# A change to a kernel

A Trainium2 kernel in raw Bass. Each change is traced through the code before it is run; then its result is given, and at the end why.

## The inputs

From the reference program:

~~~python
kernel_name = 'mk_pixart_seq_d2_seqx_r4_7b0447'
~~~

The reference program's inputs, by name, type and shape:

~~~text
x: float32 [8, 112, 256]
ctx_1024: float32 [8, 375, 256]
cond_1024: float32 [8, 256]
L0_xcond_Wq: float32 [256, 256]
L0_xcond_bq: float32 [256]
L0_xcond_Wkv: float32 [256, 512]
L0_xcond_bkv: float32 [512]
L0_xcond_Wp: float32 [256, 256]
L0_xcond_bp: float32 [256]
L0_xcond_Wss_q: float32 [256, 512]
L0_xcond_bss_q: float32 [512]
L0_xcond_Wss_kv: float32 [256, 512]
L0_xcond_bss_kv: float32 [512]
L1_xcond_ada_w: float32 [256, 1536]
L1_xcond_ada_b: float32 [1536]
L1_xcond_qkv_w: float32 [256, 768]
L1_xcond_qkv_b: float32 [768]
L1_xcond_self_o_w: float32 [256, 256]
L1_xcond_self_o_b: float32 [256]
L1_xcond_norm2_g: float32 [256]
L1_xcond_norm2_b: float32 [256]
L1_xcond_q_w: float32 [256, 256]
L1_xcond_q_b: float32 [256]
L1_xcond_kv_w: float32 [256, 512]
L1_xcond_kv_b: float32 [512]
L1_xcond_cross_o_w: float32 [256, 256]
L1_xcond_cross_o_b: float32 [256]
L1_xcond_mlp_w1: float32 [256, 1024]
L1_xcond_mlp_b1: float32 [1024]
L1_xcond_mlp_w2: float32 [1024, 256]
L1_xcond_mlp_b2: float32 [256]
~~~

## The kernel

This version passes the check below. Parts that the changes do not touch are left out, as marked.

~~~python
from contextlib import ExitStack
import numpy as np
import concourse.bass as bass
from concourse import mybir
F32 = mybir.dt.float32
BF16 = mybir.dt.bfloat16
ALU = mybir.AluOpType
ACT = mybir.ActivationFunctionType
AX_X = mybir.AxisListType.X
P = 128
B, T, L, C = 8, 112, 375, 256
H, D = 16, 16
CH = C // P
HC = P // D
# ... lines 15 to 18 left out
SCALE = float(D) ** -0.5
TERMS_K = [0, 1, 0, 1, 2, 0]
TERMS_Q = [0, 0, 1, 1, 0, 2]
NTERM = len(TERMS_K)
WIDE = B * T + P - T
QUAD = 4
DEEP = NTERM * D
# ... lines 26 to 28 left out
def wait(eng, sem, count):
    if isinstance(count, int) and count <= 0:
        return
    eng.wait_ge(sem, count)
def wait_all(eng, pairs):
    for sem, count in pairs:
        eng.wait_ge(sem, count)
class Parts:
    def __init__(self, tensor, vector, scalar, gpsimd, sync, **more):
        self.tensor, self.vector, self.scalar, self.gpsimd, self.sync = tensor, vector, scalar, gpsimd, sync
        self.more = more
class Room:
    def __init__(self, space):
        self.space, self.at = space, 0
# ... lines 43 to 65 left out
def allocate(nc, ctx, dram):
    sh = Shared()
    def sb(name, shape, dt=F32):
        return ctx.enter_context(nc.sbuf_tensor(name, shape, dt))
    sh.dram = dram
    sh.bank = [ctx.enter_context(nc.psum_tensor(f"bank{i}", [P, 512], F32)) for i in range(8)]
    sh.ident = sb("ident", [P, P])
    sh.ident_bf = sb("ident_bf", [P, P], BF16)
    sh.x = sb("x_tokens", [T, B, C])
    sh.ctx = sb("ctx_tokens", [P, B, NT, C])
    sh.ctx_mean = sb("ctx_mean", [P, B, NT])
    sh.ctx_rstd = sb("ctx_rstd", [P, B, NT])
    sh.silu_t = sb("silu_t", [P, CH, B])
    sh.mod = sb("mod", [P, len(MODS), CH, B])
    gates = [sb(f"gate{g}", [P, B * C]) for g in range(2)]
    sh.gate_space = gates
    sh.gate = [g[0:T, :].rearrange("t (b c) -> t b c", c=C) for g in gates]
    sh.wq0 = sb("wq0", [P, CH, C])
    sh.wkv0 = sb("wkv0", [P, CH, 2 * C])
    sh.wo0 = sb("wo0", [P, CH, C])
    sh.wqkv1 = sb("wqkv1", [P, CH, 3 * C])
    sh.wo1 = sb("wo1", [P, CH, C])
    sh.wq2 = sb("wq2", [P, CH, C])
    sh.wkv2 = sb("wkv2", [P, CH, 2 * C])
    sh.wo2 = sb("wo2", [P, CH, C])
    sh.bcol = sb("bias_columns", [P, 8, CH])
    sh.bhid = sb("bias_hidden", [P, HID // P])
    sh.brow = sb("bias_rows", [P, 7, C])
    sh.q_all = sb("q_stack_all", [AUG, H, WIDE], BF16)
    k_space = sb("k_stack_all", [P, H, WIDE], BF16)
    sh.k_all = k_space[0:AUG]
    mod_w = k_space[:, :, :].rearrange("p h n -> p (h n)").bitcast(F32)
    sh.wss = mod_w[:, 0:CH * 4 * C].rearrange("p (k n) -> p k n", k=CH)
    sh.ctx_t = [mod_w[:, i * CH * L:(i + 1) * CH * L].rearrange("p (c n) -> p c n", c=CH) for i in range(4)]
    at = 4 * CH * L
    sh.w1 = mod_w[:, at:at + CH * HID].rearrange("p (k n) -> p k n", k=CH)
    sh.w2 = mod_w[:, at + CH * HID:at + 2 * CH * HID].rearrange("p (k n) -> p k n", n=C)
    sh.wada = mod_w[:, at:at + CH * 6 * C].rearrange("p (k n) -> p k n", k=CH)
    sh.v_space = sb("v_all", [P, B * H * (D + 1)])
    sh.v_all = sh.v_space[0:T, :].rearrange("t (b h e) -> t b h e", b=B, h=H)
    sh.k_space = sb("k_stack", [P, 2 * H * NT * P // 2])
    stack = Room(sh.k_space)
    sh.k_st = [stack.take([AUG, H, NT * P], BF16) for i in range(2)]
    sh.v_sb = [sb(f"v_tokens{i}", [P, NT, H, D + 1]) for i in range(2)]
    return sh
BIAS_COLS = ["bq0", "bk0", "bq1", "bk1", "g2", "b2", "bq2", "bk2"]
BIAS_ROWS = ["bv0", "bp0", "bv1", "bo1", "bv2", "bo2", "bmlp2"]
def load(nc, sh, ctx, sems, ins):
    def sb(name, shape, dt=F32):
        return ctx.enter_context(nc.sbuf_tensor(name, shape, dt))
    cond, e, den, sig, silu = (sb(n, [B, C]) for n in ("cond", "cond_exp", "cond_den", "cond_sig", "cond_silu"))
    stats = sb("ctx_stats", [P, B, NT, 6])
    mv = sb("ctx_mv", [P, B, NT, 2])
    veps = sb("ctx_veps", [P, B, NT])
    half = sb("ctx_half", [P, B, NT])
    bmod = sb("bmod0", [P, 4, CH])
    cond_in, ctx_zero, zeroed, ident_set, half_set = (
        sems.new(n) for n in ("cond_in", "ctx_zero", "zeroed", "ident_set", "half_set"))
    exp_done, silu_step, silu_ready, silu_t_psum, silu_t_ready, mod_psum = (
        sems.new(n) for n in ("exp_done", "silu_step", "silu_ready", "silu_t_psum", "silu_t_ready", "mod_psum"))
    stats_done, aggr_done, veps_done = (sems.new(n) for n in ("stats_done", "aggr_done", "veps_done"))
    sh.mod_in = sems.new("mod_in")
    sh.x_in = sems.new("x_in")
    sh.wq_in = sems.new("wq_in")
    sh.ctx_in = sems.new("ctx_in")
    sh.w_in = sems.new("w_in")
    sh.ada_in = sems.new("ada_in")
    sh.late_in = sems.new("late_in")
    sh.mod_done = sems.new("mod_done")
    sh.ctx_stats_done = sems.new("ctx_stats_done")
    sh.consts_done = sems.new("consts_done")
    def chunks(w):
        return w.rearrange("(k p) n -> p k n", p=P)
    def col(v):
        return v.rearrange("(k p) -> p k", p=P)
    def sync(sp):
        sp.dma_start(cond[:, :], ins["cond_1024"]).then_inc(cond_in, 16)
        sp.dma_start(sh.wss[:, :, 0:2 * C], chunks(ins["L0_xcond_Wss_q"])).then_inc(sh.mod_in, 16)
        sp.dma_start(sh.x[:, 0:QUAD, :], ins["x"][0:QUAD].rearrange("b n c -> n b c")).then_inc(sh.x_in, 16)
        sp.dma_start(sh.x[:, QUAD:B, :], ins["x"][QUAD:B].rearrange("b n c -> n b c")).then_inc(sh.x_in, 16)
        sp.dma_start(sh.wss[:, :, 2 * C:4 * C], chunks(ins["L0_xcond_Wss_kv"])).then_inc(sh.mod_in, 16)
        with nc.allow_non_contiguous_dma(reason="biases, a few KB in all"):
            for m, v in enumerate([ins["L0_xcond_bss_q"][0:C], ins["L0_xcond_bss_q"][C:2 * C],
# ... lines 149 to 157 stand in the diff
            sp.dma_start(sh.ctx[0:rows, :, t, :],
                         ins["ctx_1024"][:, t * P:t * P + rows, :].rearrange("b p c -> p b c")).then_inc(sh.ctx_in, 16)
        sp.dma_start(sh.wkv0[:, :, :], chunks(ins["L0_xcond_Wkv"])).then_inc(sh.w_in, 16)
        sp.dma_start(sh.wo0[:, :, :], chunks(ins["L0_xcond_Wp"])).then_inc(sh.w_in, 16)
        for i, v in enumerate([ins["L0_xcond_bkv"][C:2 * C], ins["L0_xcond_bp"], ins["L1_xcond_qkv_b"][2 * C:3 * C],
                               ins["L1_xcond_self_o_b"], ins["L1_xcond_kv_b"][C:2 * C], ins["L1_xcond_cross_o_b"],
                               ins["L1_xcond_mlp_b2"]]):
            sp.dma_start(sh.brow[:, i, :], v.partition_broadcast(P)).then_inc(sh.w_in, 16)
        with nc.allow_non_contiguous_dma(reason="biases, a few KB in all"):
            for n, v in (("bk0", ins["L0_xcond_bkv"]), ("bk2", ins["L1_xcond_kv_b"])):
                for k in range(CH):
                    sp.dma_start(sh.bcol[:, BIAS_COLS.index(n), k:k + 1],
                                 v[k * P:(k + 1) * P].rearrange("(h d) -> d h", d=D)).then_inc(sh.w_in, 16)
        sp.dma_start(sh.wada, chunks(ins["L1_xcond_ada_w"])).then_inc(sh.ada_in, 16)
        for w, name in ((sh.wqkv1, "L1_xcond_qkv_w"), (sh.wo1, "L1_xcond_self_o_w"),
                        (sh.wq2, "L1_xcond_q_w"), (sh.wkv2, "L1_xcond_kv_w"), (sh.wo2, "L1_xcond_cross_o_w")):
            sp.dma_start(w[:, :, :], chunks(ins[name])).then_inc(sh.late_in, 16)
    def gpsimd(pool):
        pool.memset(sh.ident[:, :], 0.0).then_inc(zeroed, 1)
        pool.memset(sh.ident_bf[:, :], 0.0).then_inc(zeroed, 1)
        pool.wait_ge(zeroed, 2)
        for m in (sh.ident, sh.ident_bf):
            pool.affine_select(out=m[:, :], in_=m[:, :], compare_op=ALU.not_equal, fill=1.0,
                               base=0, pattern=[[-1, P]], channel_multiplier=1).then_inc(ident_set, 1)
        pool.memset(half[:, :, :], -0.5).then_inc(half_set, 1)
    def gpsimd_late(pool):
        for s in range(2):
            pool.memset(sh.v_sb[s][:, :, :, D:D + 1], 1.0).then_inc(sh.consts_done, 1)
        pool.memset(sh.q_all[:, :, B * T:], 0.0).then_inc(sh.consts_done, 1)
        pool.wait_ge(half_set, 1)
        pool.wait_ge(veps_done, 1)
        pool.tensor_tensor(sh.ctx_rstd[:, :, :], veps[:, :, :], half[:, :, :], ALU.pow).then_inc(sh.ctx_stats_done, 1)
    def scalar(act):
        act.wait_ge(cond_in, 16)
# ... lines 192 to 202 left out
    def vector_mod(dve):
        dve.wait_ge(mod_psum, 1)
        mp = sh.bank[7][:, 0:4 * CH * B].rearrange("p (m k b) -> p m k b", k=CH, b=B)
        for m in range(4):
            for k in range(CH):
                dve.tensor_scalar(sh.mod[:, m, k, :], mp[:, m, k, :], bmod[:, m, k:k + 1], MODS[m][1], ALU.add, ALU.add).then_inc(sh.mod_done, 1)
# ... lines 209 to 237 left out
def modulate_second(nc, sh, ctx, sems, ins):
    def sb(name, shape, dt=F32):
        return ctx.enter_context(nc.sbuf_tensor(name, shape, dt))
# ... lines 241 to 246 left out
    ada_b = ins["L1_xcond_ada_b"]
    part_at = [0, C, 3 * C, 4 * C]
    gate_at = [2 * C, 5 * C]
    def sync(sp):
        with nc.allow_non_contiguous_dma(reason="biases, a few KB in all"):
            for m, at in enumerate(part_at):
                sp.dma_start(bmod[:, m, :], ada_b[at:at + C].rearrange("(k p) -> p k", p=P)).then_inc(bias_in, 16)
            for g, at in enumerate(gate_at):
                sp.dma_start(bgate[:, g, :], ada_b[at:at + C].partition_broadcast(B)).then_inc(bias_in, 16)
    def sync_gates(sp):
        sp.wait_ge(gates_ready, 2)
        sp.dma_start(sh.dram["gate"], gates[:, :, :]).then_inc(gate_dram, 16)
# ... lines 259 to 272 left out
                o = (m * CH + k) * B
                for kk in range(CH):
                    last = pe.matmul(sh.bank[6][:, o:o + B], sh.wada[:, kk, part_at[m] + k * P:part_at[m] + (k + 1) * P],
                                     sh.silu_t[:, kk, :], start=kk == 0, stop=kk == CH - 1)
        last.then_inc(mod_psum, 1)
        for g in range(2):
            for kk in range(CH):
                last = pe.matmul(sh.bank[7][0:B, g * C:(g + 1) * C], sh.silu_t[:, kk, :],
                                 sh.wada[:, kk, gate_at[g]:gate_at[g] + C], start=kk == 0, stop=kk == CH - 1)
        last.then_inc(gate_psum, 1)
    return Parts(tensor, vector, None, None, sync, sync_gates=sync_gates, gate_dram=gate_dram,
                 banks_read=[(mod1_done, 4 * CH), (gates_ready, 2)])
def project(nc, sh, ctx, sems, name, eps, scale_of, bias_of, wq, bq, qkv, rooms, tensor_first=(), mod_first=(), bank_first=()):
    N4 = QUAD * T
    QUADS = B // QUAD
    def sb(n, shape, dt=F32):
        return ctx.enter_context(nc.sbuf_tensor(f"{name}_{n}", shape, dt))
    def sem(n):
        return sems.new(f"{name}_{n}")
    stats, mv = sb("stats", [T, B, 6]), sb("mv", [T, B, 2])
    veps, half, rstd = (sb(n, [T, B]) for n in ("veps", "half", "rstd"))
    def place(n, shape, dt=F32):
        room = rooms.get(n.split("_")[-1].rstrip("01"))
        return room.take(shape, dt) if room else sb(n, shape, dt)
    xn = place("xn", [T, B, C])
    xt = [place(f"xt{i}", [P, CH, N4]) for i in range(QUADS)]
    kinds = ["q", "k"] if qkv else ["q"]
    NK = len(kinds)
    full = {k: place(f"{k}_full", [P, CH, N4]) for k in kinds}
    rest = place("rest", [P, CH, N4])
    part = {k: place(f"{k}_part", [P, 3, CH, N4], BF16) for k in kinds}
    qb = sb("qb", [P, CH])
    half_set, qb_set, stats_done, aggr_done, veps_done, rstd_done, xn_done = (
        sem(n) for n in ("half_set", "qb_set", "stats_done", "aggr_done", "veps_done", "rstd_done", "xn_done"))
# ... lines 307 to 314 stand in the diff
    banks_of = {"q": sh.bank[2:4], "k": sh.bank[4:6]}
    bias_col = {"q": qb, "k": sh.bcol[:, 3, :]}
    terms = {"q": TERMS_Q, "k": TERMS_K}
    def vector_norm(dve, first=()):
        wait_all(dve, first)
        for i in range(QUADS):
            quad = slice(QUAD * i, QUAD * (i + 1))
            for b in range(B)[quad]:
                dve.bn_stats(stats[:, b, :], sh.x[:, b, :]).then_inc(stats_done, 1)
            dve.wait_ge(stats_done, QUAD * (i + 1))
            for b in range(B)[quad]:
                dve.bn_aggr(mv[:, b, :], stats[:, b, :]).then_inc(aggr_done, 1)
            dve.wait_ge(aggr_done, QUAD * (i + 1))
            dve.tensor_scalar(veps[:, quad], mv[:, quad, 1], eps, None, ALU.add).then_inc(veps_done, 1)
        dve.tensor_scalar(qb[:, :], bq, SCALE, None, ALU.mult).then_inc(qb_set, 1)
        for b in range(B):
            if b % QUAD == 0:
                dve.wait_ge(rstd_done, b // QUAD + 1)
            dve.tensor_scalar(xn[:, b, :], sh.x[:, b, :], mv[:, b, 0:1], rstd[:, b:b + 1],
                              ALU.subtract, ALU.mult).then_inc(xn_done, 1)
    def vector_modulate(dve):
        c = CH - 1
        wait_all(dve, mod_first)
        for b in range(B):
            i, j = b // QUAD, b % QUAD
            dve.wait_ge(xt_psum, CH * i + c + 1)
            dve.tensor_scalar(xt[i][:, c, j * T:(j + 1) * T], xt_bank(i, c)[:, j * T:(j + 1) * T], scale_of(c, b), bias_of(c, b),
                              ALU.mult, ALU.add).then_inc(xt_done[c], 1)
    def vector(dve, quads=range(QUADS)):
        for i in quads:
# ... lines 345 to 351 stand in the diff
                dve.wait_ge(split, 4 * at + 2)
                dve.tensor_copy(part[k][:, 1, :, :], rest[:, :, :]).then_inc(split, 1)
                dve.wait_ge(split, 4 * at + 3)
                dve.tensor_tensor(part[k][:, 2, :, :], rest[:, :, :], part[k][:, 1, :, :], ALU.subtract).then_inc(split, 1)
            if qkv:
                for j in range(0, QUAD, 2):
                    n = 2 * i + j // 2
                    dve.wait_ge(v_psum, n + 1)
                    b = QUAD * i + j
                    dve.tensor_tensor(sh.v_all[:, b:b + 2, :, 0:D],
                                      sh.bank[6 + j // 2][0:T, :].rearrange("t (j h d) -> t j h d", j=2, d=D),
                                      sh.brow[0:T, 2:3, :].rearrange("t o (h d) -> t o h d", d=D).broadcast_to([T, 2, H, D]),
                                      ALU.add).then_inc(v_done, 1)
    def gpsimd(pool):
        pool.memset(half[:, :], -0.5).then_inc(half_set, 1)
        pool.wait_ge(half_set, 1)
        for i in range(QUADS):
            quad = slice(QUAD * i, QUAD * (i + 1))
# ... lines 370 to 375 stand in the diff
            act.wait_ge(xt_psum, CH * i + 1)
            for j in range(QUAD):
                b = QUAD * i + j
                act.activation(xt[i][:, 0, j * T:(j + 1) * T], xt_bank(i, 0)[:, j * T:(j + 1) * T], ACT.Identity,
                               bias=bias_of(0, b), scale=scale_of(0, b)).then_inc(xt_done[0], 1)
        for i in range(QUADS):
            for n, k in enumerate(kinds):
                at = NK * i + n
                wait(act, split, 4 * (at - NK + 1))
                for m in range(CH):
                    act.wait_ge(proj_psum, CH * at + m + 1)
                    act.activation(full[k][:, m, :], banks_of[k][m][:, 0:N4], ACT.Identity,
                                   bias=bias_col[k][:, m:m + 1], scale=SCALE if k == "q" else 1.0).then_inc(full_done, 1)
    def tensor(pe):
        for i in range(QUADS):
            pe.wait_ge(xn_done, QUAD * (i + 1))
            if i == 1:
                wait_all(pe, bank_first)
            for c in range(CH):
# ... lines 395 to 401 stand in the diff
            for n, k in enumerate(kinds):
                for m in range(CH):
                    wait(pe, full_done, CH * (NK * (i - 1) + n) + m + 1)
                    for c in range(CH):
                        last = pe.matmul(banks_of[k][m][:, 0:N4], wq[:, c, n * C + m * P:n * C + (m + 1) * P], xt[i][:, c, :],
                                         start=c == 0, stop=c == CH - 1)
                    last.then_inc(proj_psum, 1)
            if qkv:
                if i == 0:
                    for c in range(CH):
                        pe.wait_ge(xt_done[c], QUAD * QUADS)
                for j in range(0, QUAD, 2):
                    wait(pe, v_done, 2 * (i - 1) + j // 2 + 1)
                    for jj in (j, j + 1):
                        for c in range(CH):
                            last = pe.matmul(sh.bank[6 + j // 2][0:T, (jj - j) * C:(jj - j + 1) * C], xt[i][:, c, jj * T:(jj + 1) * T],
                                             wq[:, c, 2 * C:3 * C], start=c == 0, stop=c == CH - 1)
                    last.then_inc(v_psum, 1)
    def sync(sp):
        for i in range(QUADS):
# ... lines 422 to 435 stand in the diff
    keys = KEYS if cross else [T]
    nt = len(keys)
    GH = 4
    NG = H // GH
    NU = NG * nt
    HS = 1 if cross else 4
    NS = H // HS
    LAG = 1 if cross else 2
    S_AT = [0, 3, 6, 8, 11, 14, 16, 16, 16, 16, 16, 16, 16, 16] if cross else [0, 2, 4, 4, 4, 4]
    K0, K1, V0, V1, T0, T1 = range(6)
    FILL_AT = {1: K0, 3: K1, 7: V0, 9: V1, 10: T0, 12: T1} if cross else {}
    MID_AT = {4: 0, 6: 1}
    LOAD_MAX_AT = 8
    MAX_AT = 7 if cross else 3
    TAIL_AT = {1: 0, 3: 1, 5: 2} if cross else {1: 0, 2: 1, 4: 2}
    def sb(n, shape, dt=F32):
        return ctx.enter_context(nc.sbuf_tensor(f"{name}_{n}", shape, dt))
    def sem(n):
        return sems.new(f"{name}_{n}")
    score, score_t, pv, cx, tb = [sh.bank[0], sh.bank[1], sh.bank[7]], [sh.bank[2], sh.bank[3]], sh.bank[4], sh.bank[5], sh.bank[6]
    nm_bank = (tb if cross else cx)[:, CH * T:CH * T + T // 2].bitcast(BF16)
    prob = [sb(f"prob{i}", [P, GH * T]) for i in range(2)]
    nmax, nrest, nparts = sb("nmax", [T, H]), sb("nrest", [T, H]), sb("nparts", [T, P // H, H], BF16)
    nm_t = [sb(f"nm_t{i}", [3 * H, T], BF16) for i in range(2)]
    pv_sb = sb("pv_sb", [P, NG * T])
    rden = sb("rden", [T, H])
    on = sb("on", [T, C])
    ot = sb("ot", [P, CH, T])
    if gate is not None:
        gated, bog = sb("gated", [T, C]), sb("bog", [T, C])
    if cross:
        xn = sb("xn", [P, NT, C])
        ct, kf, kr = sh.ctx_t[0:2], sh.ctx_t[2], sh.ctx_t[3]
        kp = [sb("kp", [P, 3, CH, L], BF16), Room(sh.v_space).take([P, 3, CH, L], BF16)]
    xn_done, fill_psum, fill_read, rest_done, mid_done = (
        sem(n) for n in ("xn_done", "fill_psum", "fill_read", "rest_done", "mid_done"))
    split = [sem(f"split{c}") for c in range(CH)]
    stacked = [[sem(f"stacked{s}{c}") for c in range(CH)] for s in range(2)]
    v_done, w_copied, w_ordered = sem("v_done"), sem("w_copied"), sem("w_ordered")
    v_loaded = [sem(f"v_loaded{s}") for s in range(2)]
    s_psum, max_done, nm_step, nm_psum, nm_done = (sem(n) for n in ("s_psum", "max_done", "nm_step", "nm_psum", "nm_done"))
    nparts_set, pad_set, ones_set = sem("nparts_set"), sem("pad_set"), sem("ones_set")
    nm_in = [sem(f"nm_in{s}") for s in range(2)]
    st_psum, exp_done, pv_psum, pv_read = (sem(n) for n in ("st_psum", "exp_done", "pv_psum", "pv_read"))
    tail1, rden_done, on_done, tail2, ot_done, tail3, tb_free, base_done, bog_done, gated_done = (
        sem(n) for n in ("tail1", "rden_done", "on_done", "tail2", "ot_done", "tail3", "tb_free", "base_done", "bog_done", "gated_done"))
    def has_fill(slot, k):
        b = slot + (2 if k in (K0, K1) else 1 if k in (V0, V1) else 3)
        return not isinstance(slot, int) or 0 <= b < B
    def fill_no(slot, k):
        if isinstance(slot, int):
            return sum(has_fill(s, j) for s in range(-3, slot) for j in range(6)) + sum(has_fill(slot, j) for j in range(k))
        return 6 * slot + 12 + k
    def pe_fill(pe, slot, k, par):
        wait(pe, fill_read, fill_no(slot, k))
        if k in (K0, K1):
            m = k - K0
            for c in range(CH):
                last = pe.matmul(cx[:, 0:L], wkv[:, c, m * P:(m + 1) * P], ct[par][:, c, :], start=c == 0, stop=c == CH - 1)
        elif k in (V0, V1):
            for t in ((0, 1) if k == V0 else (2,)):
                rows = keys[t]
                for c in range(CH):
                    last = pe.matmul(cx[0:rows, (t % 2) * C:(t % 2 + 1) * C], ct[1 - par][:, c, t * P:t * P + rows], wkv[:, c, C:2 * C],
                                     start=c == 0, stop=c == CH - 1)
        else:
            c = k - T0
            if c == 0:
                wait(pe, xn_done, NT * (slot + 4))
            for t, rows in enumerate(keys):
                last = pe.transpose(cx[:, t * P:t * P + rows], xn[0:rows, t, c * P:(c + 1) * P], sh.ident[0:rows, 0:rows])
        last.then_inc(fill_psum, 1)
# ... lines 508 to 514 stand in the diff
                pe.wait_ge(stacked[par][1], cnt * 16 * NTERM)
            wait(pe, max_done, NS * b + (i - 2 if i else 0))
            for h in range(i * HS, (i + 1) * HS):
                o = (h - i * HS) * T
                w = L if cross else T
                keys_h = sh.k_st[par][0:DEEP, h, 0:w] if cross else sh.k_all[0:DEEP, h, bass.ds(b * T, T)]
                last = pe.matmul(score[i % 3][:, o:o + w], sh.q_all[0:DEEP, h, bass.ds(b * T, P)], keys_h, start=True, stop=True)
            last.then_inc(s_psum, 1)
    def pe_max_t(pe, b):
        pe.wait_ge(nm_step, 4 * b + 4)
        wait(pe, nm_done, b)
        pe.transpose(nm_bank, nparts[:, :, :].rearrange("t a h -> t (a h)"),
                     sh.ident_bf[0:T, 0:T]).then_inc(nm_psum, 1)
    def pe_scores_t(pe, b, par, u, cnt):
        g, t = u // nt, u % nt
        if u == 0:
            pe.wait_ge(nm_in[par], 16 * cnt)
        wait(pe, exp_done, NU * b + u - 1)
        for j in range(GH):
            h = g * GH + j
            keys_h = sh.k_st[par][0:AUG, h, t * P:(t + 1) * P] if cross else sh.k_all[0:AUG, h, bass.ds(b * T, P)]
            last = pe.matmul(score_t[u % 2][:, j * T:(j + 1) * T], keys_h, sh.q_all[0:AUG, h, bass.ds(b * T, T)],
                             start=True, stop=True)
        last.then_inc(st_psum, 1)
    def pe_values(pe, b, par, u, cnt):
        g, t = u // nt, u % nt
        if u == 0:
            wait(pe, pv_read, b)
            if cross:
                pe.wait_ge(v_done, NT * (b + 1))
            else:
                pe.wait_ge(v_loaded[par], 16 * cnt)
        pe.wait_ge(exp_done, NU * b + u + 1)
        rows = keys[t]
        for j in range(GH):
            h = g * GH + j
            last = pe.matmul(pv[32 * j:32 * j + D + 1, g * T:(g + 1) * T], sh.v_sb[par][0:rows, t, h, :],
# ... lines 552 to 586 left out
    def act_slot(act, b, par, cnt, has_e, has_s, has_tail):
        for u in range(NU + 1):
            if has_e and u < NU:
                rows = keys[u % nt]
                act.wait_ge(st_psum, NU * b + u + 1)
                wait(act, pv_psum, NU * b + u - 1)
# ... lines 593 to 595 left out
            if has_tail and TAIL_AT.get(u) == 1:
                act.wait_ge(tail2, b)
                act.activation(ot[:, :, :], tb[:, 0:CH * T].rearrange("p (c n) -> p c n", c=CH), ACT.Copy).then_inc(ot_done, 1)
            if FILL_AT.get(u) in (K0, K1) and has_fill(b, K0):
# ... lines 600 to 602 left out
                wait(act, stacked[par][m], 16 * NTERM * cnt[0])
                act.activation(kp[par][:, 0, m, :], cx[:, 0:L], ACT.Identity, bias=bk[:, m:m + 1]).then_inc(fill_read, 1)
            if cross and u in MID_AT and has_fill(b, K0):
                m = MID_AT[u]
                act.wait_ge(rest_done, CH * (b + 2) + m + 1)
                act.activation(kp[par][:, 1, m, :], kr[:, m, :], ACT.Copy).then_inc(mid_done, 1)
            if FILL_AT.get(u) in (V0, V1) and has_fill(b, V0):
                k = FILL_AT[u]
                act.wait_ge(fill_psum, fill_no(b, k) + 1)
                wait(act, pv_psum, NU * b)
                for t in ((0, 1) if k == V0 else (2,)):
                    rows = keys[t]
                    last = act.activation(sh.v_sb[1 - par][0:rows, t, :, 0:D],
                                          cx[0:rows, (t % 2) * C:(t % 2 + 1) * C].rearrange("p (h d) -> p h d", d=D), ACT.Copy)
                last.then_inc(fill_read, 1)
            if FILL_AT.get(u) in (T0, T1) and has_fill(b, T0):
# ... lines 619 to 623 left out
                else:
                    act.activation(ct[1 - par][:, c, :], cx[:, 0:L], ACT.Copy).then_inc(fill_read, 1)
        if has_e:
            act.wait_ge(pv_psum, NU * b + NU)
            wait(act, tail1, b)
            act.activation(pv_sb[:, :], pv[:, 0:NG * T], ACT.Copy).then_inc(pv_read, 1)
    def dve_norm_context(dve, b):
        if not isinstance(b, int) or b > 0:
            dve.wait_ge(fill_psum, fill_no(b - 4, T1) + 1)
        for t in range(NT):
            x_in = sh.ctx[:, bass.ds(b, 1), t, :]
            if ln:
                dve.tensor_scalar(xn[:, t, :], x_in, sh.ctx_mean[:, bass.ds(b, 1), t], sh.ctx_rstd[:, bass.ds(b, 1), t],
                                  ALU.subtract, ALU.mult).then_inc(xn_done, 1)
            else:
                dve.tensor_copy(xn[:, t, :], x_in).then_inc(xn_done, 1)
    def dve_slot(dve, b, par, cnt, has_s, has_tail, norm_next):
        for u in range(NU + 1):
            if has_tail and TAIL_AT.get(u) == 0:
                dve.wait_ge(tail1, b)
                tp = tb[0:T, :].rearrange("t (h e) -> t h e", e=32)
                dve.reciprocal(rden[:, :], tp[:, :, D]).then_inc(rden_done, 1)
                dve.wait_ge(rden_done, b)
                dve.tensor_tensor(on[:, :].rearrange("t (h d) -> t h d", d=D), tp[:, :, 0:D],
                                  rden[:, :].rearrange("t (h o) -> t h o", o=1).broadcast_to([T, H, D]), ALU.mult).then_inc(on_done, 1)
# ... lines 649 to 659 left out
            if has_s:
                n = b + LAG
                for i in range(S_AT[u], S_AT[u + 1]):
                    dve.wait_ge(s_psum, NS * n + i + 1)
                    if i == 0:
                        wait(dve, nm_step, 4 * n)
# ... lines 666 to 668 left out
            if has_s and u == MAX_AT:
                dve.wait_ge(max_done, NS * (n + 1))
                wait(dve, nm_psum, n)
# ... lines 672 to 679 left out
                wait(dve, nm_in[(par + LAG) % 2], 16 * (cnt[1] - 1))
# ... lines 681 to 683 left out
    def pool_slot(pool, b, par, has_e):
        if has_e:
# ... lines 686 to 688 left out
            else:
                wait(pool, base_done, b)
# ... lines 691 to 701 left out
        if cross and has_fill(b, V0):
            for t, k in enumerate((V0, V0, V1)):
                if t != 1:
                    pool.wait_ge(fill_read, fill_no(b, k) + 1)
                v = sh.v_sb[1 - par][0:keys[t], t, :, 0:D]
                pool.tensor_tensor(v, v, sh.brow[0:keys[t], bv_row, :].rearrange("p (h d) -> p h d", d=D), ALU.add).then_inc(v_done, 1)
    def sp_load_half(sp, b, par, c):
        wait(sp, st_psum, NU * (b - 2) + (NU // 2) * (c + 1))
        sp.wait_ge(split[c], 3 * (b + 1))
        for s, w in enumerate(TERMS_K):
            sp.dma_start(sh.k_st[par][s * D:(s + 1) * D, c * HC:(c + 1) * HC, 0:L], kp[par][:, w, c, :]).then_inc(stacked[par][c], 16)
# ... lines 713 to 715 left out
    def sp_load_values(sp, b, par):
        wait(sp, pv_psum, NU * (b - 1))
# ... lines 718 to 733 left out
    def run_main(eng, slot, before_loop=()):
        run(slot, range(-1 if cross else -2, 1))
        wait_all(eng, before_loop)
        with eng.Fori(0, 2) as i:
            slot(2 * i + 1, 1, (i + 1, i + 2))
            slot(2 * i + 2, 0, (i + 2, i + 1 + LAG))
        run(slot, range(5, B + 1))
    def on_tensor(pe):
        return lambda b, par, cnt: pe_slot(pe, b, par, cnt, within(b, 0), within(b, LAG), within(b, -1))
# ... lines 743 to 749 left out
        return lambda b, par, cnt: sp_slot(sp, b, par, within(b, LAG), within(b, 2))
    def tensor_ahead(pe):
        wait_all(pe, ahead["tensor"])
        pe.wait_ge(w_ordered, CH)
        run(on_tensor(pe), AHEAD)
    def scalar_ahead(act):
        wait_all(act, ahead["scalar"])
        run(on_scalar(act), AHEAD)
    def vector_ahead(dve):
        wait_all(dve, ahead["vector"])
        w_heads = kr[:, :, 0:C]
        dve.tensor_copy(w_heads, wkv[:, :, 0:C]).then_inc(w_copied, 1)
        dve.wait_ge(w_copied, 1)
        for c in range(CH):
            dve.tensor_copy(wkv[:, c, 0:C].rearrange("p (m d h) -> p m d h", m=CH, h=HC),
                            w_heads[:, c, :].rearrange("p (m h d) -> p m d h", m=CH, d=D)).then_inc(w_ordered, 1)
        run(on_vector(dve), AHEAD)
    def gpsimd_pads(pool):
        for s in range(2):
            pool.memset(sh.k_st[s][:, :, L:], 0.0).then_inc(pad_set, 1)
        pool.wait_ge(pad_set, 2)
    def gpsimd_ones(pool, behind=None):
        if behind is not None:
            pool.wait_ge(split[behind], 3)
        for s in range(2):
            pool.memset(sh.k_st[s][DEEP:AUG, :, :], 1.0).then_inc(ones_set, 1)
        pool.wait_ge(ones_set, 2)
    def gpsimd_ahead(pool):
        run(on_gpsimd(pool), AHEAD)
    def sync_ahead(sp):
        sp.wait_ge(pad_set, 2)
        run(on_sync(sp), AHEAD)
    def tensor(pe):
        wait_all(pe, first["tensor"])
# ... lines 784 to 790 stand in the diff
        dve.memset(nparts[:, 3:5, :], 0.0).then_inc(nparts_set, 1)
        dve.memset(nparts[:, 5:, :], 0.0).then_inc(tb_free, 1)
        run_main(dve, on_vector(dve))
    def gpsimd(pool):
        wait_all(pool, first["gpsimd"])
        run_main(pool, on_gpsimd(pool))
    def sync(sp):
        wait_all(sp, first["sync"])
        run_main(sp, on_sync(sp))
    return Parts(tensor, vector, scalar, gpsimd, sync, tensor_ahead=tensor_ahead, vector_ahead=vector_ahead,
                 scalar_ahead=scalar_ahead, gpsimd_ahead=gpsimd_ahead, sync_ahead=sync_ahead,
                 gpsimd_pads=gpsimd_pads, gpsimd_ones=gpsimd_ones)
def phase_mlp(nc, sh, out):
    N2 = 2 * T
    NH = HID // P
    with ExitStack() as ctx:
        semaphores = ctx.enter_context(Semaphores(nc))
        def sb(n, shape, dt=F32):
            return ctx.enter_context(nc.sbuf_tensor(f"mlp_{n}", shape, dt))
        def sem(n):
            return semaphores.new(f"mlp_{n}")
        w1, w2 = sh.w1, sh.w2
        stats, mv, veps, half, rstd, pause = sb("stats", [T, 2, 6]), sb("mv", [T, 2, 2]), sb("veps", [T, 2]), sb("half", [T, 2]), sb("rstd", [T, 2]), sb("pause", [T, 1])
        xn = sb("xn", [T, 2, C])
        xt = sb("xt", [P, CH, N2])
        hid = sb("hid", [P, NH, N2])
        y, yg, yo = sb("y", [T, 2, C]), sb("yg", [T, 2, C]), sb("yo", [T, 2, C])
        half_set, stats_done, aggr_done, veps_done, rstd_done, xn_done = (
            sem(n) for n in ("half_set", "stats_done", "aggr_done", "veps_done", "rstd_done", "xn_done"))
        xt_psum, xt_done, h_psum, hid_done, y_psum, y_step, stored = (
            sem(n) for n in ("xt_psum", "xt_done", "h_psum", "hid_done", "y_psum", "y_step", "stored"))
        xt_bank, y_bank = sh.bank[0], sh.bank[5:7]
        def norm(dve, p):
            for j in range(2):
# ... lines 825 to 832 left out
            wait(dve, xt_psum, p)
# ... lines 834 to 843 left out
        def finish(dve, p):
            for j in range(2):
# ... lines 846 to 852 left out
                if j == 0:
                    wait(dve, stored, 32 * p)
                dve.tensor_tensor(yo[:, j, :], yg[:, j, :], sh.x[:, b, :].rearrange("t o c -> t (o c)"), ALU.add).then_inc(y_step, 1)
        def transposes(pe, p):
            pe.wait_ge(xn_done, 2 * p + 2)
            wait(pe, xt_done, 4 * p)
# ... lines 859 to 863 left out
        def first_matmuls(pe, p):
            pe.wait_ge(xt_done, 4 * p + 4)
            for m in range(NH):
                wait(pe, hid_done, NH * p + m - 3)
# ... lines 868 to 871 left out
        def second_matmuls(pe, p):
            wait(pe, y_step, 6 * p - 2)
# ... lines 874 to 880 left out
        with nc.Block() as block:
# ... lines 882 to 904 left out
                    modulate(dve, p + 1)
                    finish(dve, p)
                finish(dve, PAIRS - 1)
            @block.scalar
            def _(act):
                def hidden(p):
                    for m in range(NH):
                        act.wait_ge(h_psum, NH * p + m + 1)
                        if m == 0:
                            wait(act, y_psum, 2 * p)
                        act.activation(hid[:, m, :], sh.bank[1 + m % 4][:, 0:N2], ACT.Gelu_apprx_tanh,
                                       bias=sh.bhid[:, m:m + 1]).then_inc(hid_done, 1)
                hidden(0)
                with act.Fori(1, PAIRS) as p:
                    hidden(p)
            @block.tensor
            def _(pe):
                transposes(pe, 0)
                first_matmuls(pe, 0)
                transposes(pe, 1)
                second_matmuls(pe, 0)
                with pe.Fori(1, PAIRS - 1) as p:
                    first_matmuls(pe, p)
                    transposes(pe, p + 1)
                    second_matmuls(pe, p)
                first_matmuls(pe, PAIRS - 1)
                second_matmuls(pe, PAIRS - 1)
def modulation(sh, m):
    return lambda c, b: sh.mod[:, m, c, b:b + 1]
def first_layer(nc, sh, ins):
    with ExitStack() as ctx:
        sems = ctx.enter_context(Semaphores(nc))
        ld = load(nc, sh, ctx, sems, ins)
        md = modulate_second(nc, sh, ctx, sems, ins)
# ... lines 939 to 945 stand in the diff
            "gpsimd": pj.more["x_read"], "sync": []}, {
            "tensor": [(sh.w_in, w_all), (sh.mod_done, NM)], "scalar": [(sh.mod_done, NM), (sh.w_in, w_all)],
            "vector": [(sh.ctx_stats_done, 2), (sh.w_in, w_all)]})
        block = ctx.enter_context(nc.Block())
        @block.sync
        def _(sp):
            ld.sync(sp)
            md.sync(sp)
            pj.sync(sp)
            at.more["sync_ahead"](sp)
            md.more["sync_gates"](sp)
            at.sync(sp)
            sp.wait_ge(md.more["gate_dram"], 16)
            sp.wait_ge(sh.late_in, 16 * 5)
        @block.gpsimd
        def _(pool):
            ld.gpsimd(pool)
            at.more["gpsimd_pads"](pool)
            at.more["gpsimd_ones"](pool)
            pj.gpsimd(pool)
            ld.more["gpsimd_late"](pool)
            at.more["gpsimd_ahead"](pool)
            at.gpsimd(pool)
        @block.scalar
        def _(act):
            ld.scalar(act)
            pj.scalar(act)
            at.more["scalar_ahead"](act)
            at.scalar(act)
# ... lines 975 to 981 stand in the diff
            pj.vector(dve, [0])
            at.more["vector_ahead"](dve)
            pj.vector(dve, [1])
            md.vector(dve)
            at.vector(dve)
        @block.tensor
        def _(pe):
            ld.tensor(pe)
            pj.tensor(pe)
            md.tensor(pe)
            at.more["tensor_ahead"](pe)
            at.tensor(pe)
def self_attention(nc, sh):
    with ExitStack() as ctx:
        sems = ctx.enter_context(Semaphores(nc))
        gate_in = sems.new("gate_in")
        stack = Room(sh.k_space)
        pj = project(nc, sh, ctx, sems, "p1", 1e-6, modulation(sh, 5), modulation(sh, 4), sh.wqkv1, sh.bcol[:, 2, :], True,
                     {n: stack for n in ("full", "rest", "part")})
        pad_set = sems.new("pad_set")
        at = attend(nc, sh, ctx, sems, "a1", False, False, None, None, 2, sh.wo1, 3, 0, pj, {
            "tensor": pj.more["banks_read"], "gpsimd": pj.more["x_read"] + [(gate_in, 32)],
            "sync": pj.more["banks_read"] + [(pad_set, 3)]})
        block = ctx.enter_context(nc.Block())
        @block.sync
        def _(sp):
            for g in range(2):
                sp.dma_start(sh.gate[g], sh.dram["gate"][:, g, :].partition_broadcast(T)).then_inc(gate_in, 16)
            pj.sync(sp)
            at.sync(sp)
        @block.gpsimd
        def _(pool):
            pj.gpsimd(pool)
            pool.memset(sh.k_all[:, :, B * T:], 0.0).then_inc(pad_set, 1)
            pool.memset(sh.v_all[:, :, :, D:D + 1], 1.0).then_inc(pad_set, 1)
# ... lines 1017 to 1021 left out
        def _(act):
            pj.scalar(act)
            at.scalar(act)
        @block.vector
        def _(dve):
            pj.more["vector_norm"](dve)
            pj.more["vector_modulate"](dve)
            pj.vector(dve)
            at.vector(dve)
        @block.tensor
        def _(pe):
            pj.tensor(pe)
            pe.wait_ge(pad_set, 3)
            at.tensor(pe)
def cross_attention(nc, sh, ins):
    with ExitStack() as ctx:
        sems = ctx.enter_context(Semaphores(nc))
        mlp_in = sems.new("mlp_in")
        pj = project(nc, sh, ctx, sems, "p2", 1e-6, lambda c, b: sh.bcol[:, 4, c:c + 1], lambda c, b: sh.bcol[:, 5, c:c + 1],
                     sh.wq2, sh.bcol[:, 6, :], False, {"xn": Room(sh.v_space), "xt": Room(sh.gate_space[0])})
        at = attend(nc, sh, ctx, sems, "a2", True, False, sh.wkv2, sh.bcol[:, 7, :], 4, sh.wo2, 5, None, pj, {
            "tensor": pj.more["banks_read"], "gpsimd": pj.more["x_read"], "sync": []}, {"tensor": [], "scalar": [], "vector": []})
        block = ctx.enter_context(nc.Block())
        @block.sync
        def _(sp):
            sp.dma_start(sh.w1, ins["L1_xcond_mlp_w1"].rearrange("(k p) n -> p k n", p=P)).then_inc(mlp_in, 16)
            sp.dma_start(sh.w2, ins["L1_xcond_mlp_w2"].rearrange("(k p) n -> p k n", p=P)).then_inc(mlp_in, 16)
            at.more["sync_ahead"](sp)
            pj.sync(sp)
            at.sync(sp)
            sp.wait_ge(mlp_in, 32)
        @block.gpsimd
        def _(pool):
            at.more["gpsimd_pads"](pool)
            pj.gpsimd(pool)
            at.more["gpsimd_ahead"](pool)
            at.more["gpsimd_ones"](pool, behind=CH - 1)
            at.gpsimd(pool)
        @block.scalar
        def _(act):
            at.more["scalar_ahead"](act)
            pj.scalar(act)
            at.scalar(act)
        @block.vector
        def _(dve):
            at.more["vector_ahead"](dve)
            pj.more["vector_norm"](dve)
            pj.more["vector_modulate"](dve)
            pj.vector(dve)
            at.vector(dve)
        @block.tensor
        def _(pe):
            at.more["tensor_ahead"](pe)
            pj.tensor(pe)
# ... lines 1076 to 1083 stand in the diff
        sh = allocate(nc, ctx, dram)
        first_layer(nc, sh, ins)
        self_attention(nc, sh)
        cross_attention(nc, sh, ins)
        phase_mlp(nc, sh, out)
_OUT = ((B, T, C), "float32")
def kernel(**inputs):
    import numpy as _np
    import concourse.bacc as _bacc
    from concourse import mybir as _mybir
    from concourse.bass_utils import run_bass_kernel_spmd as _run
    nc = _bacc.Bacc("TRN2", target_bir_lowering=False, num_devices=1)
    arrays, ins = {}, {}
    for name, value in inputs.items():
        a = _np.ascontiguousarray(value)
        arrays[f"in_{name}_dram"] = a
        ins[name] = nc.dram_tensor(f"in_{name}_dram", a.shape, _mybir.dt.from_np(a.dtype), kind="ExternalInput").ap()
    out = nc.dram_tensor("out_0_dram", _OUT[0], _mybir.dt.from_np(_np.dtype(_OUT[1])), kind="ExternalOutput").ap()
    build(nc, ins, out)
    r = _run(nc, [arrays], core_ids=[0])
    return r.results[0]["out_0_dram"]
~~~

## The check

Each version is built for the chip and then run in the instruction-level simulator with its race detector on. The run must end, and the outputs must be finite and agree with the reference within bounds. A version can fail by a data race, a semaphore race, a deadlock, NaN or inf, wrong values, a read of memory that it has not written, or a refusal by the build. The simulator fills memory that was never written with NaN and refuses most reads of bytes that still belong to an earlier tile.

## Change 1, to the kernel above

~~~diff
--- before.py
+++ after.py
@@ -149,9 +149,13 @@
                                    ins["L0_xcond_bss_kv"][0:C], ins["L0_xcond_bss_kv"][C:2 * C]]):
                 sp.dma_start(bmod[:, m, :], col(v)).then_inc(sh.mod_in, 16)
             sp.dma_start(sh.wq0[:, :, :], chunks(ins["L0_xcond_Wq"])).then_inc(sh.wq_in, 16)
+            for n, v in (("g2", ins["L1_xcond_norm2_g"]), ("b2", ins["L1_xcond_norm2_b"])):
+                sp.dma_start(sh.bcol[:, BIAS_COLS.index(n), :], col(v)).then_inc(sh.wq_in, 16)
             for n, v in (("bq0", ins["L0_xcond_bq"]), ("bq1", ins["L1_xcond_qkv_b"][0:C]), ("bk1", ins["L1_xcond_qkv_b"][C:2 * C]),
-                         ("g2", ins["L1_xcond_norm2_g"]), ("b2", ins["L1_xcond_norm2_b"]), ("bq2", ins["L1_xcond_q_b"])):
-                sp.dma_start(sh.bcol[:, BIAS_COLS.index(n), :], col(v)).then_inc(sh.wq_in, 16)
+                         ("bq2", ins["L1_xcond_q_b"])):
+                for k in range(CH):
+                    sp.dma_start(sh.bcol[:, BIAS_COLS.index(n), k:k + 1],
+                                 v[k * P:(k + 1) * P].rearrange("(h d) -> d h", d=D)).then_inc(sh.wq_in, 16)
             sp.dma_start(sh.bhid[:, :], col(ins["L1_xcond_mlp_b1"])).then_inc(sh.wq_in, 16)
         sp.wait_ge(ctx_zero, 1)
         for t, rows in enumerate(KEYS):
@@ -307,8 +311,8 @@
     xt_done = [sem(f"xt_done{c}") for c in range(CH)]
     xt_psum, proj_psum, v_psum, full_done, v_done, split = (
         sem(n) for n in ("xt_psum", "proj_psum", "v_psum", "full_done", "v_done", "split"))
-    written = sem("written")
-    stacked = [sem(f"stacked{i}") for i in range(QUADS)]
+    w_copied, w_ordered = sem("w_copied"), sem("w_ordered")
+    stacked = [{k: sem(f"stacked_{k}{i}") for k in kinds} for i in range(QUADS)]
     all_of = {"q": sh.q_all, "k": sh.k_all}
     def xt_bank(i, c):
         return sh.bank[6 * i + c]
@@ -345,7 +349,8 @@
             for n, k in enumerate(kinds):
                 at = NK * i + n
                 dve.wait_ge(full_done, CH * (at + 1))
-                wait(dve, written, 16 * (at - NK + 1))
+                if i > 0:
+                    dve.wait_ge(stacked[i - 1][k], 16 * CH * NTERM)
                 dve.tensor_copy(part[k][:, 0, :, :], full[k][:, :, :]).then_inc(split, 1)
                 dve.wait_ge(split, 4 * at + 1)
                 dve.tensor_tensor(rest[:, :, :], full[k][:, :, :], part[k][:, 0, :, :], ALU.subtract).then_inc(split, 1)
@@ -370,6 +375,14 @@
             pool.wait_ge(veps_done, i + 1)
             pool.tensor_tensor(rstd[:, quad], veps[:, quad], half[:, quad], ALU.pow).then_inc(rstd_done, 1)
     def scalar(act):
+        wait_all(act, tensor_first)
+        for n in range(NK):
+            act.activation(rest[:, :, 0:C], wq[:, :, n * C:(n + 1) * C], ACT.Copy).then_inc(w_copied, 1)
+            act.wait_ge(w_copied, n + 1)
+            for c in range(CH):
+                act.activation(wq[:, c, n * C:(n + 1) * C].rearrange("p (m d h) -> p m d h", m=CH, h=HC),
+                               rest[:, c, 0:C].rearrange("p (m h d) -> p m d h", m=CH, d=D), ACT.Copy).then_inc(w_ordered, 1)
+            act.wait_ge(w_ordered, CH * (n + 1))
         act.wait_ge(qb_set, 1)
         wait_all(act, mod_first)
         for i in range(QUADS):
@@ -395,7 +408,7 @@
                 for j in range(QUAD):
                     last = pe.transpose(xt_bank(i, c)[:, j * T:(j + 1) * T], xn[:, QUAD * i + j, c * P:(c + 1) * P], sh.ident[0:T, 0:T])
                 last.then_inc(xt_psum, 1)
-        wait_all(pe, tensor_first)
+        pe.wait_ge(w_ordered, CH * NK)
         for i in range(QUADS):
             for c in range(CH):
                 pe.wait_ge(xt_done[c], QUAD * (i + 1))
@@ -422,14 +435,12 @@
             for n, k in enumerate(kinds):
                 at = NK * i + n
                 sp.wait_ge(split, 4 * (at + 1))
-                d = sh.dram[f"{k}_parts"]
-                sp.dma_start(d[i].rearrange("t c p n -> p t c n"), part[k][:, :, :, :]).then_inc(written, 16)
-                sp.wait_ge(written, 16 * (at + 1))
-                for t, w in enumerate(terms[k]):
-                    sp.dma_start(all_of[k][t * D:(t + 1) * D, :, i * N4:(i + 1) * N4],
-                                 d[i, w].rearrange("c (h d) n -> d (c h) n", d=D)).then_inc(stacked[i], 16)
+                for c in range(CH):
+                    for t, w in enumerate(terms[k]):
+                        sp.dma_start(all_of[k][t * D:(t + 1) * D, c * HC:(c + 1) * HC, i * N4:(i + 1) * N4],
+                                     part[k][:, w, c, :]).then_inc(stacked[i][k], 16)
     return Parts(tensor, vector, scalar, gpsimd, sync, vector_norm=vector_norm, vector_modulate=vector_modulate,
-                 stacked=stacked, stacked_count=16 * NTERM * NK,
+                 stacked=[[(stacked[i][k], 16 * CH * NTERM) for k in kinds] for i in range(QUADS)],
                  banks_read=[(full_done, CH * NK * QUADS)] + ([(v_done, 2 * QUADS)] if qkv else []),
                  x_read=[(xn_done, B)])
 def attend(nc, sh, ctx, sems, name, cross, ln, wkv, bk, bv_row, wo, bo_row, gate, stacks, first, ahead=None):
@@ -508,7 +519,7 @@
     def pe_scores(pe, b, par, lo, hi, cnt):
         for i in range(lo, hi):
             if i == 0 and isinstance(b, int) and b == 0:
-                pe.wait_ge(stacks.more["stacked"][0], stacks.more["stacked_count"])
+                wait_all(pe, stacks.more["stacked"][0])
             if cross and i == 0:
                 pe.wait_ge(stacked[par][0], cnt * 16 * NTERM)
             if cross and i * HS == HC:
@@ -784,7 +795,7 @@
         pe.wait_ge(nparts_set, 1)
         if cross:
             pe.wait_ge(ones_set, 2)
-        run_main(pe, on_tensor(pe), [(stacks.more["stacked"][1], stacks.more["stacked_count"])])
+        run_main(pe, on_tensor(pe), stacks.more["stacked"][1])
     def scalar(act):
         run_main(act, on_scalar(act))
     def vector(dve):
@@ -939,7 +950,7 @@
         NM = 4 * CH
         pj = project(nc, sh, ctx, sems, "p0", 1e-5, modulation(sh, 0), modulation(sh, 1), sh.wq0, sh.bcol[:, 0, :], False,
                      {"xn": Room(sh.v_space), "xt": Room(sh.gate_space[0]), "full": Room(sh.gate_space[1]), "rest": Room(sh.gate_space[1][:, 1024:])},
-                     tensor_first=[(sh.wq_in, 16 * 8)], mod_first=[(sh.mod_done, NM)], bank_first=[(sh.mod_done, NM)])
+                     tensor_first=[(sh.wq_in, 16 * 12)], mod_first=[(sh.mod_done, NM)], bank_first=[(sh.mod_done, NM)])
         w_all = 16 * 13
         at = attend(nc, sh, ctx, sems, "a0", True, True, sh.wkv0, sh.bcol[:, 1, :], 0, sh.wo0, 1, None, pj, {
             "tensor": pj.more["banks_read"] + md.more["banks_read"] + [(sh.consts_done, 4)],
@@ -975,7 +986,7 @@
         @block.vector
         def _(dve):
             ld.vector(dve)
-            pj.more["vector_norm"](dve, [(sh.wq_in, 16 * 8), (sh.x_in, 32)])
+            pj.more["vector_norm"](dve, [(sh.wq_in, 16 * 12), (sh.x_in, 32)])
             ld.more["vector_mod"](dve)
             pj.more["vector_modulate"](dve)
             ld.more["vector_late"](dve)
@@ -1076,8 +1087,6 @@
             at.tensor(pe)
 def build(nc, ins, out):
     dram = {
-        "q_parts": nc.dram_tensor("q_parts", (B // QUAD, 3, CH, P, QUAD * T), BF16, kind="Internal").ap(),
-        "k_parts": nc.dram_tensor("k_parts", (B // QUAD, 3, CH, P, QUAD * T), BF16, kind="Internal").ap(),
         "gate": nc.dram_tensor("gate_rows", (B, 2, C), F32, kind="Internal").ap(),
     }
     with ExitStack() as ctx:
~~~

### Trace

1. Hunks in diff order.
- Loads: `g2`, `b2` stay whole-column. `bq0`, `bq1`, `bk1`, `bq2` load per chunk `k` as `(h d) -> d h`. All increment `sh.wq_in`.
- `project` semaphores: `written` goes; `w_copied` and `w_ordered` arrive; `stacked` becomes a list of dicts by kind.
- `vector`: the `written` wait becomes one on `stacked[i - 1][k]`.
- `scalar`: a weight reorder in place through `rest`.
- `tensor`: waits on `w_ordered`.
- `sync`: direct SBUF to SBUF DMAs from `part` into `q_all`/`k_all`; the DRAM trip goes.
- Returned `stacked` holds pair lists; `pe_scores` and `run_main` use them.
- `wq_in` counts go from 8 to 12, twice. `q_parts`, `k_parts` go.

2. Count of `wq_in`. `wq0` gives 1, `g2`/`b2` give 2, four names times CH = 2 give 8, and `bhid` gives 1: 12 DMAs, 192. Both waits ask for `16 * 12`, the full total, so no partial completion can meet them. The new bias loops stand inside the existing `allow_non_contiguous_dma` block. Their source is [16, 8] and destination [128, 1], the same form as the printed `bk0` load.

3. Is the permutation consistent? H = 16, D = 16, HC = 8. In chunk m the old column is 16h + d. The new one comes from `p (m h d) -> p m d h` into `p (m d h) -> p m d h`, so it is 8d + h. The projection puts column 8d + h on partition 8d + h. The bias order `(h d) -> d h` flattened puts element 16h + d at partition 8d + h as well. `bias_col` uses `qb` (from rows 0, 2 or 6 of `bcol`) and row 3; these are `bq0`, `bq1`, `bq2` and `bk1`, exactly the four permuted names. `g2` and `b2`, rows 4 and 5, scale the input channels and rightly stay plain.

4. Does the DMA land where the old one did? Source `part[k][:, w, c, :]` is [128, 448], partition 8d + h. Destination is `[t * D:(t + 1) * D, c * HC:(c + 1) * HC, i * N4:(i + 1) * N4]`, [16, 8, 448]. Walking d, then h, then n, both sides agree, with head 8c + h. The old `d (c h) n` gave the same. For c = 1, t = 5, i = 1 the destination is rows 80 to 95, heads 8 to 15, columns 448 to 895. That stays inside DEEP = 96 and below the pad at 896. Partitions are addressed through dim 0 only on both sides, as the Trainium skill's page "DMA: Bandwidth & Descriptors" asks; the run of 448 BF16 is contiguous.

5. ACT reorder, trip n = 0. `wait_all(act, tensor_first)` covers the load in p0. In p1 and p2 the weights are covered by `sp.wait_ge(sh.late_in, 16 * 5)` ending the first block. The copy writes `rest[:, :, 0:C]`, 256 of 448 columns. `act.wait_ge(w_copied, 1)` precedes both reading `rest` and overwriting `wq`. The two writes give `w_ordered` = 2, and ACT waits for 2 before trip n = 1 overwrites `rest`. The last p1 trip reaches 4; PE waits for `CH * NK`, which is 2, 4, 2 in p0, p1, p2. Operands are SBUF FP32, with at most three free dims (m, d, h), which suits a 4-D operand.

6. Does `rest` have room and no other user then? In p0 it is `gate_space[1][:, 1024:]`: 1024 floats for 896, and `full` takes 0 to 895. In p1 the sum in `k_space` is 1792 + 896 + 2688 = 5376 of 6144 floats. In p2 it is its own tensor. DVE writes `rest` only after `full_done`, which ACT raises after its waits on `w_ordered`, so the two users are ordered.

7. p1 V columns: PE reads `wq[:, c, 2 * C:3 * C]`, while the reorder touches columns 0 to 2C - 1 only. V, its bias row and `wo` stay in plain order. Q and K in p1 both get the same order and both are unstacked, so scores match.

8. What did the removed `written` waits protect? One use was reusing `part`. Now for i = 1 DVE waits `stacked[0][k]` >= 16 * 2 * 6 = 192, the full total of that semaphore, so all reads are finished. For i = 0 nothing has used `part`. Another possible use was ordering `rest` between kinds: p1, at = 1 has no wait on `stacked`. Its first op writes `part["k"]` from `full["k"]`; `dve.wait_ge(split, 5)` then demands all four earlier DVE ops plus this one before `rest` is rewritten. That closes. SP's mid waits guarded the DRAM reads, which are gone.

9. `full` reuse: ACT waits `split` >= 4 * (at - NK + 1); p1, at = 2 waits 4, meaning Q of quad 0 is split. Good. SP waits `split` >= 4 * (at + 1) before reading `part`, so it never reads half a split.

10. PE readers. Before batch 0, `wait_all(pe, stacks.more["stacked"][0])` waits each kind at 192. Slots up to 0 reach b = 2 in self attention; the 128-column read covers 224 to 351, inside quad 0. b = 3 would read 336 to 463, and in the loop it follows `stacked[1]`. Hence every new DMA is awaited at its full count before its block ends, and `k_space` can be reused by `gpsimd_pads` in the cross block.

11. Can it deadlock? In the first block SP issues all `wq_in` loads before `ctx_zero`. ACT finishes the load part, then waits 192 and reorders, depending on no PE result. PE waits `w_ordered`; ACT then needs `qb_set` and `mod_done`, from DVE, which waits on ACT later through `full_done`. DVE's i = 1 wait needs SP's `pj.sync`, which stands before `sync_ahead` and needs only `split`. In the cross block `sync_ahead` precedes `pj.sync`, while DVE and ACT also run their ahead parts first, so the orders agree. No cycle appears.

12. Semaphores grow by at most 3 per block (six in, three out in p1), and names carry the `p0_` prefix, distinct from attend's `a0_w_copied`. Any use of `stacked` in left-out lines cannot be checked.

13. Weighing: no fault was found. The riskiest new access is the DVE overwrite of `part[k]` while DMAs from quad 0 still read it, closed by `dve.wait_ge(stacked[i - 1][k], 16 * CH * NTERM)`. Next is the in-place reorder of `wq`, closed by `pe.wait_ge(w_ordered, CH * NK)`. The version is expected to pass.

Verdict before the run: it passes the check (chance of passing: 90 in 100).

### Result

The version passed the check. It also gave the right result on a Trainium2 chip.

## Why change 1 passed

A near version failed with a semaphore race:

~~~text
SemaphoreRace: DVE (I-3991) waits for semaphore $118 p1_stacked0 >= 192, which can be met by SP (I-3547) (incremented it to 16), SP (I-3548) (incremented it to 32), SP (I-3549) (incremented it to 48), SP (I-3550) (incremented it to 64), SP (I-3551) (incremented it to 80), SP (I-3552) (incremented it to 96), SP (I-3553) (incremented it to 112), SP (I-3554) (incremented it to 128), SP (I-3555) (incremented it to 144), SP (I-3556) (incremented it to 160), SP (I-3557) (incremented it to 176), SP (I-3558) (incremented it to 192) and also by SP (I-3551) (incremented it to 80), SP (I-3552) (incremented it to 96), SP (I-3553) (incremented it to 112), SP (I-3554) (incremented it to 128), SP (I-3555)  [cut]
~~~

From that version to this one (the hunks that bear on the fault; 2 others are left out):

~~~diff
--- before.py
+++ after.py
@@ -313,5 +313,5 @@
         sem(n) for n in ("xt_psum", "proj_psum", "v_psum", "full_done", "v_done", "split"))
     w_copied, w_ordered = sem("w_copied"), sem("w_ordered")
-    stacked = [sem(f"stacked{i}") for i in range(QUADS)]
+    stacked = [{k: sem(f"stacked_{k}{i}") for k in kinds} for i in range(QUADS)]
     all_of = {"q": sh.q_all, "k": sh.k_all}
     def xt_bank(i, c):
@@ -351,5 +351,5 @@
                 dve.wait_ge(full_done, CH * (at + 1))
                 if i > 0:
-                    dve.wait_ge(stacked[i - 1], 16 * CH * NTERM * (n + 1))
+                    dve.wait_ge(stacked[i - 1][k], 16 * CH * NTERM)
                 dve.tensor_copy(part[k][:, 0, :, :], full[k][:, :, :]).then_inc(split, 1)
                 dve.wait_ge(split, 4 * at + 1)
@@ -439,7 +439,7 @@
                     for t, w in enumerate(terms[k]):
                         sp.dma_start(all_of[k][t * D:(t + 1) * D, c * HC:(c + 1) * HC, i * N4:(i + 1) * N4],
-                                     part[k][:, w, c, :]).then_inc(stacked[i], 16)
+                                     part[k][:, w, c, :]).then_inc(stacked[i][k], 16)
     return Parts(tensor, vector, scalar, gpsimd, sync, vector_norm=vector_norm, vector_modulate=vector_modulate,
-                 stacked=stacked, stacked_count=16 * CH * NTERM * NK,
+                 stacked=[[(stacked[i][k], 16 * CH * NTERM) for k in kinds] for i in range(QUADS)],
                  banks_read=[(full_done, CH * NK * QUADS)] + ([(v_done, 2 * QUADS)] if qkv else []),
                  x_read=[(xn_done, B)])
~~~

The riskiest place is the reuse of `part[k]` for quad 1 while the direct DMAs still read quad 0's terms. The DRAM trip and its `written` wait are gone, so only `dve.wait_ge(stacked[i - 1][k], 16 * CH * NTERM)` protects the buffer. One kind issues CH * NTERM = 12 DMAs of 16 each. The wait for 192 is therefore the full total of a semaphore that belongs to that kind alone.

In the near version, `p1_stacked0` took 12 Q and 12 K DMAs, 384 in all. The wait `16 * CH * NTERM * (n + 1)` asked for 192 at n = 0. I-3991 is likely that wait. The message lists SP I-3547 to I-3558 as one set that meets it, and a second set that begins at I-3551; the cut hides the rest, which likely includes K DMAs. The value 192 did not prove that every Q read had finished.

The Trainium skill's page "DMA: Bandwidth & Descriptors" states the same rule: DMAs in flight that share a semaphore can fill each other's count, since issue order does not order completion. The dictionary `stacked_{k}{i}` removes the mixture. The kernel before the change waited on `stacked` only at its full total and guarded `part` with `written`, a semaphore on which SP waited after each single DMA.

The trace in hindsight. The forecast was right. Step 8 decided it: DVE waits for 16 * 2 * 6 = 192, the full total of the one kind's semaphore, before `part` is rewritten. Recounting gives 12 DMAs for `wq_in`, 5376 of 6144 floats in `k_space`, and 2, 4 and 2 for `w_ordered`. Step 12 left open whether unseen lines use `stacked`; the pass settles that for this build. Step 11's absence of a cycle rested partly on left-out load and slot lines, and the completed run settles it as well.

To carry over. When DMAs of several buffers share one completion semaphore and a wait asks for less than its total, check whether DMAs of another buffer can be in flight and fill the count. A semaphore per buffer, awaited at its full total, closes that doubt.
